# A change to a kernel

A Trainium2 kernel in raw Bass. Each change is traced through the code before it is run; then its result is given, and at the end why.

## The inputs

From the reference program:

~~~python
kernel_name = 'mk_flamingo_gated_d4_seqx_r8_492d82'
~~~

The reference program's inputs, by name, type and shape:

~~~text
x: float32 [4, 512, 128]
ctx_1024: float32 [4, 77, 128]
mask_BxS2_bk0: bool [4, 77]
mask_BxS2_ff1: float32 [4, 77]
mask_Bx1xSxS2_ik1: int32 [4, 1, 512, 77]
g_xattn: float32 [4]
g_ffn: float32 [4]
L0_xattn_ln_x_g: float32 [128]
L0_xattn_ln_x_b: float32 [128]
L0_xattn_ln_l_g: float32 [128]
L0_xattn_ln_l_b: float32 [128]
L0_xattn_q_gamma: float32 [64]
L0_xattn_k_gamma: float32 [64]
L0_xattn_W_q: float32 [128, 128]
L0_xattn_W_kv: float32 [128, 256]
L0_xattn_W_out: float32 [128, 128]
L0_xattn_b_out: float32 [128]
L0_ffn_Wg: float32 [128, 8]
L0_ffn_bg: float32 [8]
L0_ffn_W0: float32 [8, 128, 512]
L0_ffn_b0: float32 [8, 512]
L0_ffn_W1: float32 [8, 128, 512]
L0_ffn_b1: float32 [8, 512]
L0_ffn_W2: float32 [8, 512, 128]
L0_ffn_b2: float32 [8, 128]
L1_xattn_Wq: float32 [128, 128]
L1_xattn_bq: float32 [128]
L1_xattn_Wk: float32 [128, 128]
L1_xattn_bk: float32 [128]
L1_xattn_Wv: float32 [128, 128]
L1_xattn_bv: float32 [128]
L1_xattn_Wo: float32 [128, 128]
L1_xattn_bo: float32 [128]
L1_ffn_router_w: float32 [128, 8]
L1_ffn_router_b: float32 [8]
L1_ffn_w1: float32 [8, 128, 512]
L1_ffn_b1: float32 [8, 512]
L1_ffn_w2: float32 [8, 512, 128]
L1_ffn_b2: float32 [8, 128]
L2_xattn_Wq: float32 [128, 128]
L2_xattn_bq: float32 [128]
L2_xattn_Wk: float32 [128, 128]
L2_xattn_bk: float32 [128]
L2_xattn_Wv: float32 [128, 128]
L2_xattn_bv: float32 [128]
L2_xattn_Wp: float32 [128, 128]
L2_xattn_bp: float32 [128]
L2_ffn_W_fc: float32 [512, 128]
L2_ffn_ln_w: float32 [512]
L2_ffn_ln_b: float32 [512]
L2_ffn_W_proj: float32 [128, 512]
L3_xattn_Wq: float32 [128, 128]
L3_xattn_bq: float32 [128]
L3_xattn_Wk: float32 [128, 128]
L3_xattn_bk: float32 [128]
L3_xattn_Wv: float32 [128, 128]
L3_xattn_bv: float32 [128]
L3_xattn_Wo: float32 [128, 128]
L3_xattn_bo: float32 [128]
L3_ffn_w_gate: float32 [352, 128]
L3_ffn_w_up: float32 [352, 128]
L3_ffn_w_down: float32 [128, 352]
~~~

## The kernel

This version passes the check below. Parts that the changes do not touch are left out, as marked.

~~~python
from contextlib import ExitStack
import numpy as np
import concourse.bass as bass
from concourse import mybir
F32 = mybir.dt.float32
# ... lines 6 to 11 stand in the diff
B, S, D = 4, 512, 128
CTX = 77
P = 128
TB = S // P
NT = B * TB
T = B * S
H0, DH0 = 2, 64
H, DH = 16, 8
E, HID = 8, 512
HC = HID // P
I3 = 352
CAP = 256
# ... lines 24 to 28 left out
WIN = 3
FIRST_HEAD = [min(P * c // CTX, H - WIN) for c in range(RC)]
# ... lines 31 to 36 stand in the diff
COL = {}
for _name, _n in [("lnx_g", 1), ("lnx_b", 1), ("lnl_g", 1), ("lnl_b", 1), ("q_gamma", 1), ("k_gamma", 1),
# ... lines 39 to 43 left out
MAT = {n: i for i, n in enumerate(
    ["wq0", "wk0", "wv0", "wo0", "wq1", "wk1", "wv1", "wo1", "wq2", "wk2", "wv2", "wo2", "wq3", "wk3", "wv3", "wo3",
# ... lines 46 to 57 stand in the diff
        def sem(name):
            return ctx.enter_context(nc.semaphore(name))
        ps = ctx.enter_context(nc.psum_tensor("ps", [P, 8, 512], F32))
        x = sb("x", [P, NT, D])
        cols = sb("cols", [P, NCOL])
        rows = sb("rows", [P, NROW])
# ... lines 64 to 69 left out
        wa = sb("wa", [P, E, HID])
        wb = sb("wb", [P, E, HID])
# ... lines 72 to 78 stand in the diff
        vc0 = sb("vc0", [CTX, B, D])
        kT = sb("kT", [P, 3, B, CTX])
# ... lines 81 to 91 left out
        tg = sb("tg", [P, 8])
# ... lines 93 to 98 left out
        xn = sb("xn", [P, TB, D])
        xnT = sb("xnT", [P, S])
        xnT1 = sb("xnT1", [P, B, S])
# ... lines 102 to 116 left out
        gact = sb("gact", [P, 2, S])
        hg = sb("hg", [P, 2, S])
# ... lines 119 to 130 stand in the diff
        rT = wc[:, 0:5, :, :].rearrange("p a b c -> p (a b c)").rearrange("p (t c q) -> p t c q", t=2, c=RC)
        qT = sb("qT", [P, S])
# ... lines 133 to 148 left out
        def col(name, j=0, p=P):
            a = COL[name][0] + j
            return cols[0:p, a:a + 1]
# ... lines 152 to 154 left out
        def mat(name):
            return mats[:, MAT[name], :]
        ident = mat("ident")
        def bank(k, n=512, p=P):
            return ps[0:p, k, 0:n]
        ld_x = [sem(f"ld_x{b}") for b in range(B)]
        ld_ctx, ld_small, ld_mats = sem("ld_ctx"), sem("ld_small"), sem("ld_mats")
# ... lines 162 to 166 left out
        xn_ready, xT_ready, xnT_ready = sem("xn_ready"), sem("xT_ready"), sem("xnT_ready")
        pre_pe, pre_dve, pre_act, pre_pool = sem("pre_pe"), sem("pre_dve"), sem("pre_act"), sem("pre_pool")
        pre_var, pre_rstd = sem("pre_var"), sem("pre_rstd")
        kbd_ready = sem("kbd_ready")
        out_ready = sem("out_ready")
        a0 = {n: sem("a0_" + n) for n in ["qkv", "qkvc", "ss", "rs", "qkn", "qkT", "qkTc", "s", "mx", "p", "pT",
                                          "pTv", "pTa", "pv", "on", "oT", "oTc", "y"]}
        moe = [{n: sem(f"moe{m}_" + n) for n in ["lg", "top", "e", "cb", "cT", "cTc", "b2", "h", "g", "hg",
# ... lines 175 to 180 stand in the diff
        f3 = {n: sem("f3_" + n) for n in ["h", "t", "u", "q", "T", "Tc", "yt"]}
        block = ctx.enter_context(nc.Block())
        def wait(eng, s, value):
            if isinstance(value, int) and value <= 0:
                return
            eng.wait_ge(s, value)
# ... lines 187 to 206 left out
        def after(s, b, last):
            return (s, b + 1) if not last else (s + 1, 0)
# ... lines 209 to 211 left out
        def _(sp):
# ... lines 213 to 220 left out
            sp.dma_start(e1w1[:, :, :], e1_w1_in).then_inc(ld_moe1, 16)
            sp.dma_start(e1w2[:, :, :, :], e1_w2_in).then_inc(ld_moe1, 16)
            sp.dma_start(raw[:, 0:HID], fc_in).then_inc(ld_late, 16)
            sp.dma_start(raw[:, HID:2 * HID].rearrange("p (c d) -> p c d", c=HC), proj_in).then_inc(ld_late, 16)
            sp.dma_start(raw[:, 2 * HID:2 * HID + 6 * D].rearrange("p (t n) -> p t n", t=2), gu_in)\
# ... lines 226 to 231 stand in the diff
        @block.gpsimd
        def _(pool):
            steps = Steps(pool, pool_step)
            def power(n, ready, done, count, at=0):
                wait(pool, ready, count)
                pool.tensor_tensor(rstd[:, at:at + n], ve[:, at:at + n], mhalf[:, at:at + n], ALU.pow)\
                    .then_inc(done, 1)
            def build_kbd(l, b):
                pool.tensor_tensor(kbd_h[:, bass.ds(b * H, H), :],
                                   kT[:, l - 1, b, :].unsqueeze(1).to_broadcast([P, H, CTX]),
                                   hmask[:, :].unsqueeze(2).to_broadcast([P, H, CTX]), ALU.mult)\
                    .then_inc(kbd_ready, 1)
# ... lines 244 to 249 stand in the diff
            for b in range(B):
# ... lines 251 to 293 left out
            plain(1)
# ... lines 295 to 300 stand in the diff
                power(1, f2["v"], f2["r"], b * TB + (i + 1), at=8 + i)
# ... lines 302 to 314 left out
        def _(pe):
            def transpose_xn(s, b):
                pe.wait_ge(xn_ready, b + (s * B + 1))
                k = b + s * B
                if not (isinstance(k, int) and k == 0):
                    pe.wait_ge(xnT_ready, k)
                for i in range(TB):
                    ins = pe.transpose(ps[:, 7, i * P:(i + 1) * P], xn[:, i, :], ident)
                ins.then_inc(xT_ready, 1)
            def over(main):
                over_batches(pe, None, main)
# ... lines 326 to 443 left out
            def logits(m, b):
                for i in range(TB):
# ... lines 446 to 496 stand in the diff
                if u == 7:
                    pe.wait_ge(lw_dve, 1)
                    pe.matmul(ps[:, 7, 0:2], mat("ones"), small[:, 0, 0:2], start=True, stop=True).then_inc(lw_pe, 1)
# ... lines 500 to 518 left out
                    pe.wait_ge(lw_act, 2)
# ... lines 520 to 526 stand in the diff
                a = att[l]
                def queries(b):
                    pe.wait_ge(xnT_ready, b + (s * B + 1))
                    pe.matmul(bank(7), mat(f"wq{l}"), xnT[:, :], start=True, stop=True).then_inc(a["q"], 1)
# ... lines 531 to 585 left out
            def route1(b, last):
                pe.wait_ge(xnT_ready, b + (3 * B + 1))
                logits(1, b)
                if not last:
# ... lines 590 to 611 stand in the diff
                    pe.wait_ge(xnT_ready, b + (5 * B + 1))
                wait(pe, f2["g"], b * TB + (i - 1))
# ... lines 614 to 670 left out
        def _(act):
            act.dma_start(rows[:, :], rows_in).then_inc(ld_small, 16)
            act.dma_start(cols[:, :], cols_in).then_inc(ld_small, 16)
            act.dma_start(hmask[:, :], hmask_in).then_inc(ld_small, 16)
            act.dma_start(vmask[:, :, :], vmask_in).then_inc(ld_small, 16)
# ... lines 676 to 687 stand in the diff
                else:
                    act.activation(xnT[:, :], bank(7), ACT.Copy).then_inc(xnT_ready, 1)
            def over(main):
                over_batches(act, None, main)
            act.wait_ge(ld_small, 9 * 16)
# ... lines 693 to 712 left out
            for h in range(H0):
                ins = act.activation(kc0[:, h, :, :].rearrange("p b k -> p (b k)"), bank(0, B * CTX), ACT.Copy,
                                     scale=kgam[:, 1 + h:2 + h])
# ... lines 716 to 751 left out
            def copy_oT(b, a):
                act.wait_ge(a["oT"], b + 1)
                act.activation(oT[:, :], bank(4), ACT.Copy).then_inc(a["oTc"], 1)
            copy_xT(0, 0)
# ... lines 756 to 764 stand in the diff
                    for t in range(2):
                        ins = act.activation(guT[:, t, :], ps[:, 6 + t, 0:I3], ACT.Copy)
# ... lines 767 to 772 left out
            def moe0(b, last):
                a = moe[0]
                act.wait_ge(a["top"], b + 1)
# ... lines 776 to 782 stand in the diff
                    if u >= 2:
                        act.wait_ge(a["hg"], b * E * HC + (u - 1))
# ... lines 785 to 788 left out
            def attention(s, l):
                a = att[l]
                scale = DH ** -0.5 if l == 3 else 1.0
# ... lines 792 to 821 left out
            def route1(b, last):
                if not last:
                    copy_xT(3, b + 1)
# ... lines 825 to 842 stand in the diff
                wait(act, f2["T"], b * TB + (i - 1))
                act.activation(gact[:, i % 2, :], bank(i % 2), ACT.Gelu).then_inc(f2["g"], 1)
            def ffn2(b, last):
                for i in range(TB):
                    act.wait_ge(f2["T"], b * TB + (i + 1))
# ... lines 848 to 883 left out
        def _(dve):
# ... lines 885 to 912 left out
            def ln_a(s, b):
                stats(lambda i: tile(b, i), TB).then_inc(ln_var, 1)
            def ln_b(s, b):
# ... lines 916 to 921 stand in the diff
                    steps(ins)
                    stats(lambda i: xn[:, i, :], TB).then_inc(ln0_var, 1)
                    return
                if s == 7:
                    steps(ins)
                    f = xn[:, :, :].rearrange("p a d -> p (a d)")
                    n = TB * D // BLK
                    ins = quantise(f, f, n, qz[:, :], qe[:, :], small[:, 5, 0:n], small[:, 6, 0:n], small[:, 7, 0:n])
                ins.then_inc(xn_ready, 1)
# ... lines 931 to 935 left out
            def over(main):
                over_batches(V, steps, main)
            def residual(b, y, gate, l):
                steps(V.scalar_tensor_tensor(out=xb(b), in0=y.rearrange("p (i d) -> p i d", i=TB), scalar=gate,
                                             in1=xb(b), op0=ALU.mult, op1=ALU.add))
                if l is not None:
                    steps(V.tensor_tensor(xb(b), xb(b), resc[:, l:l + 1, :].to_broadcast([P, TB, D]), ALU.add))
# ... lines 943 to 949 left out
                ins = V.tensor_scalar(acc[:, l - 1, :], mat("ones"), col(f"bv{l}"), None, ALU.mult)
# ... lines 951 to 1058 left out
            ln_b(0, 0)
            ln_c(0)
# ... lines 1061 to 1074 stand in the diff
                    V.wait_ge(a["b2"], b + 1)
                    steps(V.tensor_copy(acc[:, :, :].rearrange("p i d -> p (i d)"), bank(6)))
                for u in range(nu):
# ... lines 1078 to 1099 stand in the diff
                steps(V.tensor_tensor(small[:, 1, 0:TB * E].rearrange("p (i e) -> p i e", e=E),
# ... lines 1101 to 1103 left out
            def moe0(b, last):
# ... lines 1105 to 1118 left out
                iota = row("iota").unsqueeze(1).to_broadcast([P, TB, E])
                ix = small[:, 5, 0:2 * TB].rearrange("p (i k) -> p i k", k=2)
# ... lines 1121 to 1125 left out
                    ins = V.tensor_tensor(t[k], t[k], small[:, 7 + k, 0:TB].unsqueeze(2).to_broadcast([P, TB, E]),
                                          ALU.mult)
# ... lines 1128 to 1134 stand in the diff
                    V.wait_ge(ld_late, 64)
                    V.tensor_reduce(small[:, 0, 0:2], w, AX.X, ALU.add, apply_absolute_value=True).then_inc(lw_dve, 1)
# ... lines 1137 to 1149 left out
                        ins = V.tensor_scalar(osb[:, c, :], mat("ones"), col("ln_b", c), None, ALU.mult)
# ... lines 1151 to 1164 left out
            def attention(s, l):
# ... lines 1166 to 1183 left out
                                V.sem_inc(a["sb"], 1)
# ... lines 1185 to 1224 left out
                V.sem_inc(a["x"], 1)
# ... lines 1226 to 1228 left out
            def route1(b, last):
# ... lines 1230 to 1241 stand in the diff
                steps(V.reciprocal(small[:, 6, 0:TB], small[:, 5, 0:TB]))
                steps(V.tensor_tensor(sc1[:, bass.ds(b * TB, TB), :], ex,
# ... lines 1244 to 1286 stand in the diff
                steps(V.bn_stats(st2[:, i, :], gact[:, i % 2, :]))
                steps(V.bn_aggr(mv2[:, i, :], st2[:, i, :]))
                V.tensor_scalar(ve[:, 8 + i:9 + i], mv2[:, i, 1:2], LN_EPS, None, ALU.add).then_inc(f2["v"], 1)
# ... lines 1290 to 1332 left out
def constants():
    ident = np.eye(P, dtype=np.float32)
    ones = np.ones((P, P), np.float32)
    lower = np.triu(np.ones((P, P), np.float32), 1)
# ... lines 1337 to 1342 left out
def lay_out(a):
    ident, ones, lower, hmask, vmask = constants()
    n = {k: np.asarray(v) for k, v in a.items()}
    c = {
        "lnx_g": n["L0_xattn_ln_x_g"], "lnx_b": n["L0_xattn_ln_x_b"], "lnl_g": n["L0_xattn_ln_l_g"],
        "lnl_b": n["L0_xattn_ln_l_b"], "q_gamma": np.tile(n["L0_xattn_q_gamma"], H0),
        "k_gamma": np.tile(n["L0_xattn_k_gamma"], H0), "ln_w": n["L2_ffn_ln_w"], "ln_b": n["L2_ffn_ln_b"],
# ... lines 1350 to 1361 left out
        m[f"w{k}3"] = n[f"L3_xattn_W{k}"]
# ... lines 1363 to 1369 stand in the diff
    gu = np.stack([np.pad(n[f"L3_ffn_w_{k}"], pad).reshape(3, P, D).transpose(1, 0, 2).reshape(P, 3 * D)
                   for k in ("gate", "up")], 1)
    return {
        "x": n["x"].reshape(B, TB, P, D).transpose(0, 2, 1, 3),
        "ctx": n["ctx_1024"].transpose(1, 0, 2),
        "mask0": np.tile(n["mask_BxS2_bk0"].reshape(1, -1), (P, 1)),
        "mask3": n["mask_Bx1xSxS2_ik1"].reshape(B, TB, P, CTX).transpose(2, 0, 1, 3).reshape(P, NT, CTX),
        "cols": cols, "rows": rows, "mats": mats, "hmask": hmask, "vmask": vmask,
        "wr": np.concatenate([n["L0_ffn_Wg"], n["L1_ffn_router_w"]], 1),
# ... lines 1379 to 1384 stand in the diff
def kernel(**inputs):
# ... lines 1386 to 1388 left out
    arrays = {f"{k}_dram": np.ascontiguousarray(v) for k, v in lay_out(inputs).items()}
# ... lines 1390 to 1395 stand in the diff
~~~

## The check

Each version is built for the chip and then run in the instruction-level simulator with its race detector on. The run must end, and the outputs must be finite and agree with the reference within bounds. A version can fail by a data race, a semaphore race, a deadlock, NaN or inf, wrong values, a read of memory that it has not written, or a refusal by the build. The simulator fills memory that was never written with NaN and refuses most reads of bytes that still belong to an earlier tile.

## Change 1, to the kernel above

~~~diff
--- before.py
+++ after.py
@@ -6,6 +6,7 @@
 U32 = mybir.dt.uint32
 I32 = mybir.dt.int32
 U8 = mybir.dt.uint8
+BF16 = mybir.dt.bfloat16
 ALU = mybir.AluOpType
 ACT = mybir.ActivationFunctionType
 AX = mybir.AxisListType
@@ -31,6 +32,8 @@
 CHUNK_ROWS = [min(P, ROWS - P * c) for c in range(RC)]
 NEG = -3.4028234663852886e38
 BITS = 30
+SLOT_TILES = CAP // P
+NV = 5
 VW = WIN * (DH + 1)
 BLK = 16
 C3 = [(0, 128), (128, 128), (256, 96)]
@@ -46,12 +49,12 @@
      "ident", "ones", "lower"])}
 ROW = {}
 for _name, _n in [("bo0", D), ("bo1", D), ("bo2", D), ("bo3", D), ("g", 8), ("bg", E), ("br", E), ("iota", E),
-                  ("mask1", B * CTX)]:
+                  ("mask1", B * CTX), ("slots", CAP)]:
     ROW[_name] = (max([a + n for a, n in ROW.values()], default=0), _n)
 NROW = max(a + n for a, n in ROW.values())
 def flamingo_kernel(nc, x_in, ctx_in, mask0_in, mask3_in, cols_in, rows_in, mats_in, hmask_in, vmask_in, wr_in,
                     e0_w0_in, e0_w1_in, e0_w2_in, e0_b2_in, e1_w1_in, e1_w2_in, e1_b2_in,
-                    fc_in, proj_in, gu_in, down_in, out):
+                    ids_in, fc_in, proj_in, gu_in, down_in, xn_rows, y_rows, out):
     with ExitStack() as ctx:
         def sb(name, shape, dt=F32):
             return ctx.enter_context(nc.sbuf_tensor(name, shape, dt))
@@ -72,7 +75,7 @@
         wc = sb("wc", [P, E, HC, D])
         e1w1 = sb("e1w1", [P, E, HID])
         e1w2 = sb("e1w2", [P, E, HC, D])
-        b2s = sb("b2s", [E, 2, D])
+        b2s = sb("b2s", [E, D])
         ctxs = sb("ctxs", [CTX, B, D])
         ctxT = sb("ctxT", [P, B, CTX])
         kc0 = sb("kc0", [P, H0, B, CTX])
@@ -119,12 +122,29 @@
         small = sb("small", [P, 12, 32])
         eqs = sb("eqs", [P, NT * E])
         gts = sb("gts", [P, NT * E])
-        thr = sb("thr", [P, 4, E], U32)
+        thr = sb("thr", [P, 10, E], U32)
         idx8 = sb("idx8", [P, TB, 8], U32)
         top8 = sb("top8", [P, TB, 8])
         comb = sb("comb", [P, TB, E])
         combT = sb("combT", [E, S])
         acc = sb("acc", [P, TB, D])
+        xg = xnT1[:, :, :].rearrange("p b (i d) -> p (b i) d", i=TB)
+        wa_f = wa[:, :, :].rearrange("p e n -> p (e n)")
+        onehot = wb[:, :, :].rearrange("p e n -> p (e n)").bitcast(BF16)\
+            .rearrange("p (t j n) -> p t j n", t=2, j=NT)
+        y_slots = wa_f[:, 0:E * CAP].rearrange("p (n d) -> p n d", d=D)
+        xgT = wa_f[:, E * CAP:E * CAP + 2 * CAP].rearrange("p (t n) -> p t n", t=2)
+        b2_row = wa_f[0:1, E * CAP + 2 * CAP:E * CAP + 2 * CAP + E * D]
+        hid = wc[:, 0:4, :, :].rearrange("p a b c -> p (a b c)").rearrange("p (t c n) -> p t c n", t=2, c=HC)
+        y_load = wc[:, 4:8, :, :].rearrange("p a b c -> p (a b) c")
+        reach = wa_f[:, 0:3 * NT * E].rearrange("p (k e t) -> p k e t", k=3, e=E)
+        ids = sb("ids", [P, NT, 2])
+        spare = wa_f[:, E * CAP + 2 * CAP + E * D:]
+        slot = spare[:, 0:NT * E].rearrange("p (t e) -> p t e", e=E)
+        known = spare[:, NT * E:NT * E + NT * E * NV // 2].bitcast(BF16).rearrange("p (t e v) -> p t e v", e=E, v=NV)
+        iota_s = sb("iota_s", [P, CAP], BF16)
+        slot_row = sb("slot_row", [P, E, SLOT_TILES], U32)
+        slot_w = sb("slot_w", [P, E, SLOT_TILES])
         sc1 = sb("sc1", [P, NT, E])
         wsel = sb("wsel", [P, NT, E])
         sc_sb = wb[:, 0:6, :].rearrange("p a b -> p (a b)")[:, 0:2 * ROWS].rearrange("p (t r) -> p t r", t=2)
@@ -175,6 +195,10 @@
                                                  "y", "acc"]} for m in range(2)]
         att = [None] + [{n: sem(f"att{l}_" + n) for n in ["q", "qc", "s", "sb", "mx", "sub", "t", "p", "pv", "on",
                                                           "oT", "oTc", "y", "x"]} for l in (1, 2, 3)]
+        x1 = {n: sem("x1_" + n) for n in ["rows", "zero", "b2", "oh", "iv", "ix", "T", "Tc", "h", "hr", "y", "ys",
+                                          "added"]}
+        x1_got = [sem(f"x1_got{k}") for k in range(2)]
+        ld_y = [sem(f"ld_y{b}") for b in range(B)]
         tk_cnt, tk_tot, tk_eq, tk_rank, tk_done = (sem("tk_" + n) for n in ["cnt", "tot", "eq", "rank", "done"])
         lw_dve, lw_pe, lw_act = sem("lw_dve"), sem("lw_pe"), sem("lw_act")
         f2 = {n: sem("f2_" + n) for n in ["h", "g", "v", "r", "n", "T", "Tc", "yt"]}
@@ -226,6 +250,16 @@
                 .then_inc(ld_late, 16)
             sp.dma_start(oT[:, 0:I3], down_in).then_inc(ld_late, 16)
             for b in range(B):
+                sp.wait_ge(xn_ready, 3 * B + b + 1)
+                sp.dma_start(xn_rows[b * S:(b + 1) * S, :].rearrange("(i p) d -> p i d", p=P), xn[:, :, :])\
+                    .then_inc(x1["rows"], 16)
+                if b == 0:
+                    sp.dma_start(b2_row, e1_b2_in.rearrange("(a e) d -> a (e d)", a=1)).then_inc(x1["b2"], 16)
+            sp.wait_ge(x1["added"], E * SLOT_TILES * 16)
+            for b in range(B):
+                sp.dma_start(y_load[:, b * TB:(b + 1) * TB, :],
+                             y_rows[b * S:(b + 1) * S, :].rearrange("(i p) d -> p i d", p=P)).then_inc(ld_y[b], 16)
+            for b in range(B):
                 sp.wait_ge(out_ready, b + 1)
                 sp.dma_start(out[b], x[:, TB * b:TB * b + TB, :]).then_inc(stored, 16)
             sp.wait_ge(stored, 16 * B)
@@ -244,6 +278,9 @@
             def ln(s, b):
                 power(TB, ln_var, ln_rstd, s * B + b + 1)
             steps(pool.memset(mhalf[:, :], -0.5))
+            steps(pool.memset(hg[:, 0, 0:D], 0.0))
+            pool.dma_start(y_rows.rearrange("(t p) d -> p t d", p=P), hg[:, 0:1, 0:D].to_broadcast([P, NT, D]))\
+                .then_inc(x1["zero"], 16)
             pool.memset(ve[:, :], 1.0).then_inc(pre_pool, 1)
             pool.memset(kbd[:, B * ROWS:], 0.0)
             pool.wait_ge(pre_act, 2)
@@ -295,6 +332,26 @@
             attention(2, 1)
             with pool.Fori(0, B - 1) as b:
                 ln(3, b + 1)
+            pool.wait_ge(x1["rows"], B * 16)
+            pool.wait_ge(x1["zero"], 16)
+            def fetch(e):
+                pool.wait_ge(x1["ix"], e + 1)
+                wait(pool, x1["T"], e - 1)
+                for j in range(SLOT_TILES):
+                    at = bass.IndirectOffsetOnAxis(ap=slot_row[:, e, j:j + 1], axis=0)
+                    pool.indirect_dma_start(xg[:, e * SLOT_TILES + j, :], None, xn_rows[:, :], at)\
+                        .then_inc(x1_got[e % 2], 16)
+            fetch(0)
+            fetch(1)
+            for e in range(E):
+                if e + 2 < E:
+                    fetch(e + 2)
+                pool.wait_ge(x1["ys"], e + 1)
+                wait(pool, x1["added"], e * SLOT_TILES * 16)
+                for j in range(SLOT_TILES):
+                    at = bass.IndirectOffsetOnAxis(ap=slot_row[:, e, j:j + 1], axis=0)
+                    pool.indirect_dma_start(y_rows[:, :], at, y_slots[:, e * SLOT_TILES + j, :], None,
+                                            compute_op=ALU.add).then_inc(x1["added"], 16)
             ln(4, 0)
             attention(4, 2)
             def hidden(b, i):
@@ -446,51 +503,43 @@
                     ins = pe.matmul(ps[:, 6, i * E:(i + 1) * E], xnT[:, i * P:(i + 1) * P], wr[:, m * E:(m + 1) * E],
                                     start=True, stop=True)
                 ins.then_inc(moe[m]["lg"], 1)
-            def experts(m, b, last):
-                a = moe[m]
+            def experts(b, last):
+                a = moe[0]
                 nu = E * HC
-                w_up, w_dn, src = (wa, wc, xnT) if m == 0 else (e1w1, e1w2, None)
-                rhs = xnT[:, :] if m == 0 else xnT1[:, bass.ds(b, 1), :].rearrange("p a s -> p (a s)")
                 def up(u):
                     e, c = u // HC, u % HC
                     if u >= 2:
                         pe.wait_ge(a["hg"], b * nu + (u - 1))
-                    ins = pe.matmul(bank(u % 2), w_up[:, e, c * P:(c + 1) * P], rhs, start=True, stop=True)
-                    if m == 0:
-                        ins = pe.matmul(bank(2 + u % 2), wb[:, e, c * P:(c + 1) * P], rhs, start=True, stop=True)
-                    ins.then_inc(a["h"], 1)
+                    pe.matmul(bank(u % 2), wa[:, e, c * P:(c + 1) * P], xnT[:, :], start=True, stop=True)
+                    pe.matmul(bank(2 + u % 2), wb[:, e, c * P:(c + 1) * P], xnT[:, :], start=True, stop=True)\
+                        .then_inc(a["h"], 1)
                 def bias_rows():
                     pe.wait_ge(a["cb"], b + 1)
-                    src_w = comb
                     for i in range(TB):
                         ins = pe.transpose(ps[0:E, 6, i * P:(i + 1) * P], comb[:, i, :], ident)
                     ins.then_inc(a["cT"], 1)
                     pe.wait_ge(a["cTc"], b + 1)
                     for i in range(TB):
-                        ins = pe.matmul(ps[:, 6, i * P:(i + 1) * P], combT[:, i * P:(i + 1) * P], b2s[:, m, :],
+                        ins = pe.matmul(ps[:, 6, i * P:(i + 1) * P], combT[:, i * P:(i + 1) * P], b2s[:, :],
                                         start=True, stop=True)
                     ins.then_inc(a["b2"], 1)
                 up(0)
-                if m == 1:
-                    pe.wait_ge(a["cb"], b + 1)
                 for u in range(nu):
                     e, c = u // HC, u % HC
                     if u + 1 < nu:
                         up(u + 1)
                     if u == 3:
                         bias_rows()
-                    if m == 0 and last:
+                    if last:
                         late_weights(u)
-                    if u == nu - 2 and m == 0:
+                    if u == nu - 2:
                         transpose_xn(*after(1, b, last))
-                    if u == nu - 2 and m == 1 and last:
-                        transpose_xn(4, 0)
                     pe.wait_ge(a["hg"], b * nu + (u + 1))
                     if c == 0 and e >= 2:
                         pe.wait_ge(a["acc"], b * E + (e - 1))
                     for i in range(TB):
                         ins = pe.matmul(ps[:, 4 + e % 2, i * P:(i + 1) * P], hg[:, u % 2, i * P:(i + 1) * P],
-                                        w_dn[:, e, c, :], start=(c == 0 and i == 0), stop=(c == HC - 1),
+                                        wc[:, e, c, :], start=(c == 0 and i == 0), stop=(c == HC - 1),
                                         skip_group_check=True)
                     ins.then_inc(a["y"], 1)
             def late_weights(u):
@@ -520,7 +569,7 @@
             def moe0(b, last):
                 pe.wait_ge(xnT_ready, b + (B + 1))
                 logits(0, b)
-                experts(0, b, last)
+                experts(b, last)
             pe.wait_ge(ld_moe0, 48)
             over(moe0)
             def attention(s, l):
@@ -590,22 +639,65 @@
                     transpose_xn(3, b + 1)
                 pe.wait_ge(moe[1]["top"], b + 1)
             over(route1)
-            with pe.Fori(0, BITS) as k:
+            with pe.Fori(0, BITS // 2) as k:
                 pe.wait_ge(tk_cnt, k + 1)
-                pe.matmul(ps[:, 0, 0:E], mat("ones"), small[:, 2, 0:E], start=True, stop=True).then_inc(tk_tot, 1)
+                pe.matmul(ps[:, 0, 0:3 * E], mat("ones"), small[:, 2, 0:3 * E], start=True, stop=True)\
+                    .then_inc(tk_tot, 1)
             pe.wait_ge(tk_eq, 1)
             pe.matmul(ps[:, 0, 0:E], mat("ones"), small[:, 2, 0:E], start=True, stop=True).then_inc(tk_tot, 1)
-            pe.matmul(ps[:, 1, 0:NT * E], mat("lower"), eqs[:, 0:NT * E], start=True, stop=False,
-                      skip_group_check=True)
-            for k in range(1, NT):
-                ins = pe.matmul(ps[:, 1, k * E:NT * E], mat("ones"), eqs[:, 0:(NT - k) * E], start=False,
-                                stop=(k == NT - 1), skip_group_check=True)
-            ins.then_inc(tk_rank, 1)
+            def ranks(k, chosen):
+                pe.matmul(ps[:, k, 0:NT * E], mat("lower"), chosen(0, NT * E), start=True, stop=False,
+                          skip_group_check=True)
+                for t in range(1, NT):
+                    ins = pe.matmul(ps[:, k, t * E:NT * E], mat("ones"), chosen(0, (NT - t) * E), start=False,
+                                    stop=(t == NT - 1), skip_group_check=True)
+                ins.then_inc(tk_rank, 1)
+            ranks(1, lambda a, b: eqs[:, a:b])
+            pe.wait_ge(tk_done, 1)
+            ranks(2, lambda a, b: eqs[:, a:b])
+            def by_slot(e):
+                pe.wait_ge(x1["oh"], e + 1)
+                for j in range(SLOT_TILES):
+                    for t in range(NT):
+                        ins = pe.matmul(ps[:, 6, j * NV:(j + 1) * NV], onehot[:, e % 2, t, j * P:(j + 1) * P],
+                                        known[:, t, e, :], start=(t == 0), stop=(t == NT - 1))
+                ins.then_inc(x1["iv"], 1)
+            def up1(e):
+                pe.wait_ge(x1["Tc"], e + 1)
+                wait(pe, x1["hr"], e - 1)
+                for c in range(HC):
+                    ins = pe.matmul(ps[:, 2 * (e % 2) + c // 2, c % 2 * CAP:(c % 2 + 1) * CAP],
+                                    e1w1[:, e, c * P:(c + 1) * P], xgT[:, e % 2, :], start=True, stop=True)
+                ins.then_inc(x1["h"], 1)
+            def down1(e):
+                pe.wait_ge(x1["hr"], e + 1)
+                wait(pe, x1["ys"], e - 1)
+                for j in range(SLOT_TILES):
+                    o = ps[:, 4 + e % 2, j * D:(j + 1) * D]
+                    pe.matmul(o, mat("ones")[0:1, :], b2_row[:, e * D:(e + 1) * D], start=True, stop=False)
+                    for c in range(HC):
+                        ins = pe.matmul(o, hid[:, e % 2, c, j * P:(j + 1) * P], e1w2[:, e, c, :], start=False,
+                                        stop=(c == HC - 1))
+                ins.then_inc(x1["y"], 1)
+            by_slot(0)
+            pe.wait_ge(x1["ix"], 1)
+            by_slot(1)
             pe.wait_ge(ld_moe1, 32)
-            pe.wait_ge(tk_done, 1)
-            def moe1(b, last):
-                experts(1, b, last)
-            over(moe1)
+            pe.wait_ge(x1["b2"], 16)
+            for e in range(E):
+                pe.wait_ge(x1_got[e % 2], (e // 2 + 1) * SLOT_TILES * 16)
+                wait(pe, x1["Tc"], e)
+                for j in range(SLOT_TILES):
+                    ins = pe.transpose(ps[:, 7, j * P:(j + 1) * P], xg[:, e * SLOT_TILES + j, :], ident)
+                ins.then_inc(x1["T"], 1)
+                if e >= 1:
+                    down1(e - 1)
+                if e + 2 < E:
+                    pe.wait_ge(x1["ix"], e + 2)
+                    by_slot(e + 2)
+                up1(e)
+            down1(E - 1)
+            transpose_xn(4, 0)
             attention(4, 2)
             def up2(b, i):
                 if i == 0:
@@ -676,12 +768,10 @@
             act.dma_start(mask0[:, :], mask0_in).then_inc(ld_small, 16)
             act.dma_start(mask3[:, :, :], mask3_in).then_inc(ld_small, 16)
             act.dma_start(wr[:, :], wr_in).then_inc(ld_small, 16)
-            act.dma_start(b2s[:, 0, :], e0_b2_in).then_inc(ld_small, 16)
-            act.dma_start(b2s[:, 1, :], e1_b2_in).then_inc(ld_small, 16)
+            act.dma_start(b2s[:, :], e0_b2_in).then_inc(ld_small, 16)
+            act.dma_start(ids[:, :, :], ids_in).then_inc(ld_small, 16)
             def copy_xT(s, b):
                 act.wait_ge(xT_ready, b + (s * B + 1))
-                if s == 3:
-                    act.activation(xnT1[:, bass.ds(b, 1), :].rearrange("p a s -> p (a s)"), bank(7), ACT.Copy)
                 if s == 0:
                     act.activation(xnT[:, :], bank(7), ACT.Identity, bias=col("lnl_b"), scale=col("lnl_g"))\
                         .then_inc(xnT_ready, 1)
@@ -756,9 +846,9 @@
             for i in range(TB):
                 copy_qkv(0, i, i)
             over(att0)
-            def copy_combT(m, b):
-                act.wait_ge(moe[m]["cT"], b + 1)
-                act.activation(combT[:, :], ps[0:E, 6, :], ACT.Copy).then_inc(moe[m]["cTc"], 1)
+            def copy_combT(b):
+                act.wait_ge(moe[0]["cT"], b + 1)
+                act.activation(combT[:, :], ps[0:E, 6, :], ACT.Copy).then_inc(moe[0]["cTc"], 1)
             def late_weights(u):
                 if u == 22:
                     act.wait_ge(lw_pe, 3)
@@ -776,7 +866,7 @@
                 act.activation(small[:, 4, 0:TB], small[:, 3, 0:TB], ACT.Exp).then_inc(a["e"], 1)
                 for u in range(E * HC):
                     if u == 3:
-                        copy_combT(0, b)
+                        copy_combT(b)
                     if last:
                         late_weights(u)
                     act.wait_ge(a["h"], b * E * HC + (u + 1))
@@ -825,18 +915,18 @@
                 act.wait_ge(moe[1]["top"], b + 1)
                 act.activation(small[:, 4, 0:TB * E], small[:, 3, 0:TB * E], ACT.Exp).then_inc(moe[1]["e"], 1)
             over(route1)
-            def moe1(b, last):
-                a = moe[1]
-                for u in range(E * HC):
-                    if u == 3:
-                        copy_combT(1, b)
-                    act.wait_ge(a["h"], b * E * HC + (u + 1))
-                    if u >= 2:
-                        act.wait_ge(a["y"], b * E * HC + (u - 1))
-                    act.activation(hg[:, u % 2, :], bank(u % 2), ACT.Relu, bias=col("c1", u)).then_inc(a["hg"], 1)
-                if last:
-                    copy_xT(4, 0)
-            over(moe1)
+            for e in range(E):
+                act.wait_ge(x1["T"], e + 1)
+                wait(act, x1["h"], e - 1)
+                act.activation(xgT[:, e % 2, :], bank(7, CAP), ACT.Copy).then_inc(x1["Tc"], 1)
+                act.wait_ge(x1["h"], e + 1)
+                wait(act, x1["y"], e - 1)
+                for c in range(HC):
+                    ins = act.activation(hid[:, e % 2, c, :],
+                                         ps[:, 2 * (e % 2) + c // 2, c % 2 * CAP:(c % 2 + 1) * CAP], ACT.Relu,
+                                         bias=col("c1", e * HC + c))
+                ins.then_inc(x1["hr"], 1)
+            copy_xT(4, 0)
             attention(4, 2)
             def gelu(b, i):
                 act.wait_ge(f2["h"], b * TB + (i + 1))
@@ -916,6 +1006,8 @@
                 k = b + s * B
                 V.wait_ge(ln_rstd, k + 1)
                 wait(V, xT_ready, k)
+                if s == 3:
+                    wait(V, x1["rows"], b * 16)
                 for i in range(TB):
                     ins = center(xn[:, i, :], tile(b, i), i)
                 if s == 0:
@@ -1061,14 +1153,14 @@
             lengths(0)
             scale_qk(0)
             over(att0)
-            def combine(m, b, last, w):
-                a = moe[m]
+            def combine(b, last):
+                a = moe[0]
                 nu = E * HC
                 def gather(e):
                     V.wait_ge(a["y"], b * nu + (e * HC + HC))
                     for i in range(TB):
                         ins = V.scalar_tensor_tensor(out=acc[:, i, :], in0=ps[:, 4 + e % 2, i * P:(i + 1) * P],
-                                                     scalar=w(i, e), in1=acc[:, i, :], op0=ALU.mult, op1=ALU.add)
+                                                     scalar=comb[:, i, e:e + 1], in1=acc[:, i, :], op0=ALU.mult, op1=ALU.add)
                     steps(ins)
                     V.sem_inc(a["acc"], 1)
                 def start():
@@ -1078,22 +1170,21 @@
                     e, c = u // HC, u % HC
                     if u == 4:
                         start()
-                    if u == 12 and (m == 0 or last):
-                        ln_a(*(after(1, b, last) if m == 0 else (4, 0)))
-                    if u == 14 and (m == 0 or last):
-                        ln_b(*(after(1, b, last) if m == 0 else (4, 0)))
-                    if m == 0 and last:
+                    if u == 12:
+                        ln_a(*after(1, b, last))
+                    if u == 14:
+                        ln_b(*after(1, b, last))
+                    if last:
                         late_weights(u)
-                    if m == 0:
-                        V.wait_ge(a["g"], b * nu + (u + 1))
-                        if u >= 2:
-                            V.wait_ge(a["y"], b * nu + (u - 1))
-                        V.scalar_tensor_tensor(out=hg[:, u % 2, :], in0=bank(u % 2), scalar=col("b0", u),
-                                               in1=gact[:, u % 2, :], op0=ALU.add, op1=ALU.mult).then_inc(a["hg"], 1)
+                    V.wait_ge(a["g"], b * nu + (u + 1))
+                    if u >= 2:
+                        V.wait_ge(a["y"], b * nu + (u - 1))
+                    V.scalar_tensor_tensor(out=hg[:, u % 2, :], in0=bank(u % 2), scalar=col("b0", u),
+                                           in1=gact[:, u % 2, :], op0=ALU.add, op1=ALU.mult).then_inc(a["hg"], 1)
                     if c == 1 and e >= 1:
                         gather(e - 1)
                 gather(E - 1)
-                residual(b, acc[:, :, :].rearrange("p i d -> p (i d)"), tg[:, 4 + m:5 + m], None)
+                residual(b, acc[:, :, :].rearrange("p i d -> p (i d)"), tg[:, 4:5], None)
             def logits(m, b):
                 V.wait_ge(moe[m]["lg"], b + 1)
                 r = row("bg" if m == 0 else "br")
@@ -1128,7 +1219,8 @@
                 steps(ins)
                 V.tensor_tensor(comb[:, :, :], t[0], t[1], ALU.add).then_inc(a["cb"], 1)
                 V.wait_ge(a["cb"], b + 1)
-                combine(0, b, last, lambda i, e: comb[:, i, e:e + 1])
+                combine(b, last)
+            V.wait_ge(x1["zero"], 16)
             def late_weights(u):
                 w = raw[:, 0:2 * HID].rearrange("p (t n) -> p t n", t=2)
                 if u == 6:
@@ -1230,12 +1322,13 @@
                 a = moe[1]
                 if not last:
                     ln_a(3, b + 1)
-                    ln_b(3, b + 1)
                 lg = logits(1, b)
                 steps(V.tensor_reduce(small[:, 2, 0:TB], lg, AX.X, ALU.max))
                 V.tensor_tensor(small[:, 3, 0:TB * E].rearrange("p (i e) -> p i e", e=E), lg,
                                 small[:, 2, 0:TB].unsqueeze(2).to_broadcast([P, TB, E]), ALU.subtract)\
                     .then_inc(a["top"], 1)
+                if not last:
+                    ln_b(3, b + 1)
                 V.wait_ge(a["e"], b + 1)
                 ex = small[:, 4, 0:TB * E].rearrange("p (i e) -> p i e", e=E)
                 steps(V.tensor_reduce(small[:, 5, 0:TB], ex, AX.X, ALU.add))
@@ -1244,43 +1337,90 @@
                                       small[:, 6, 0:TB].unsqueeze(2).to_broadcast([P, TB, E]), ALU.mult))
             over(route1)
             sc_e = sc1[:, :, :].rearrange("p t e -> p e t")
-            reach = eqs[:, 0:NT * E].rearrange("p (e t) -> p e t", e=E)
-            V.memset(thr[:, 0, 0:E], 0)
-            steps(V.memset(thr[:, 1, 0:E], 1 << (BITS - 1)))
+            best, bits, tries, enough = thr[:, 0:1, :], thr[:, 1:4, :], thr[:, 4:7, :], thr[:, 7:10, :]
+            V.memset(best, 0)
+            for n in range(3):
+                ins = V.memset(bits[:, n, :], (n + 1) << (BITS - 2))
+            steps(ins)
             steps.restart()
-            with V.Fori(0, BITS) as k:
+            with V.Fori(0, BITS // 2) as k:
                 steps.restart()
-                steps(V.tensor_tensor(thr[:, 2, 0:E], thr[:, 0, 0:E], thr[:, 1, 0:E], ALU.bitwise_or))
-                steps(V.tensor_tensor(reach, sc_e, thr[:, 2, 0:E].bitcast(F32).unsqueeze(2).to_broadcast([P, E, NT]),
+                steps(V.tensor_tensor(tries, best.to_broadcast([P, 3, E]), bits, ALU.bitwise_or))
+                for n in range(3):
+                    ins = V.tensor_tensor(reach[:, n, :, :], sc_e,
+                                          tries[:, n, :].bitcast(F32).unsqueeze(2).to_broadcast([P, E, NT]),
+                                          ALU.is_ge)
+                steps(ins)
+                V.tensor_reduce(small[:, 2, 0:3 * E].rearrange("p (k e) -> p k e", e=E), reach, AX.X, ALU.add)\
+                    .then_inc(tk_cnt, 1)
+                steps(V.tensor_scalar(bits, bits, 2, None, ALU.logical_shift_right))
+                V.wait_ge(tk_tot, k + 1)
+                steps(V.tensor_scalar(enough, bank(0, 3 * E).rearrange("p (k e) -> p k e", e=E), float(CAP), None,
                                       ALU.is_ge))
-                V.tensor_reduce(small[:, 2, 0:E], reach, AX.X, ALU.add).then_inc(tk_cnt, 1)
-                steps(V.tensor_scalar(thr[:, 1, 0:E], thr[:, 1, 0:E], 1, None, ALU.logical_shift_right))
-                V.wait_ge(tk_tot, k + 1)
-                steps(V.tensor_scalar(thr[:, 3, 0:E], bank(0, E), float(CAP), None, ALU.is_ge))
-                steps(V.copy_predicated(thr[:, 0, 0:E], thr[:, 3, 0:E], thr[:, 2, 0:E]))
+                for n in range(3):
+                    steps(V.copy_predicated(best[:, 0, :], enough[:, n, :], tries[:, n, :]))
             steps.restart()
             above = gts[:, :].rearrange("p (t e) -> p t e", e=E)
             equal = eqs[:, :].rearrange("p (t e) -> p t e", e=E)
-            cut = thr[:, 0, 0:E].bitcast(F32).unsqueeze(1).to_broadcast([P, NT, E])
+            cut = best[:, 0, :].bitcast(F32).unsqueeze(1).to_broadcast([P, NT, E])
             V.tensor_tensor(above, sc1[:, :, :], cut, ALU.is_gt)
             steps(V.tensor_tensor(equal, sc1[:, :, :], cut, ALU.is_equal))
             V.tensor_reduce(small[:, 2, 0:E], gts[:, :].rearrange("p (t e) -> p e t", e=E), AX.X, ALU.add)\
                 .then_inc(tk_eq, 1)
-            V.wait_ge(tk_tot, BITS + 1)
+            V.tensor_copy(iota_s[:, :], rows[:, ROW["slots"][0]:ROW["slots"][0] + CAP])
+            V.tensor_copy(known[:, :, :, 0:2], ids[:, :, :].unsqueeze(2).to_broadcast([P, NT, E, 2]))
+            steps(V.tensor_copy(known[:, :, :, 2], sc1[:, :, :]))
+            steps(V.tensor_tensor(slot[:, :, :], sc1[:, :, :], known[:, :, :, 2], ALU.subtract))
+            steps(V.tensor_copy(known[:, :, :, 3], slot[:, :, :]))
+            steps(V.tensor_tensor(known[:, :, :, 4], slot[:, :, :], known[:, :, :, 3], ALU.subtract))
+            V.wait_ge(tk_tot, BITS // 2 + 1)
             steps(V.tensor_scalar(small[:, 3, 0:E], bank(0, E), -1.0, float(CAP), ALU.mult, ALU.add))
             V.wait_ge(tk_rank, 1)
-            rank = wsel[:, :, :]
-            steps(V.tensor_tensor(rank, bank(1, NT * E).rearrange("p (t e) -> p t e", e=E),
+            chosen = wsel[:, :, :]
+            steps(V.tensor_tensor(chosen, bank(1, NT * E).rearrange("p (t e) -> p t e", e=E),
                                   small[:, 3, 0:E].unsqueeze(1).to_broadcast([P, NT, E]), ALU.is_lt))
-            steps(V.tensor_tensor(rank, rank, equal, ALU.mult))
-            steps(V.tensor_tensor(rank, rank, above, ALU.add))
-            steps(V.tensor_tensor(rank, rank, sc1[:, :, :], ALU.mult))
-            V.sem_inc(tk_done, 1)
-            def moe1(b, last):
-                V.tensor_copy(comb[:, :, :], wsel[:, bass.ds(b * TB, TB), :]).then_inc(moe[1]["cb"], 1)
-                V.wait_ge(moe[1]["cb"], b + 1)
-                combine(1, b, last, lambda i, e: comb[:, i, e:e + 1])
-            over(moe1)
+            steps(V.tensor_tensor(chosen, chosen, equal, ALU.mult))
+            V.tensor_tensor(equal, chosen, above, ALU.add).then_inc(tk_done, 1)
+            V.wait_ge(tk_done, 1)
+            steps(V.tensor_scalar(slot[:, :, :], equal, -float(2 * T), float(2 * T), ALU.mult, ALU.add))
+            V.wait_ge(tk_rank, 2)
+            steps(V.tensor_tensor(slot[:, :, :], slot[:, :, :], bank(2, NT * E).rearrange("p (t e) -> p t e", e=E),
+                                  ALU.add))
+            def onehots(e):
+                wait(V, x1["iv"], e - 1)
+                for t in range(NT):
+                    ins = V.tensor_scalar(onehot[:, e % 2, t, :], iota_s[:, :], slot[:, t, e:e + 1], None,
+                                          ALU.is_equal)
+                ins.then_inc(x1["oh"], 1)
+            def scale(e):
+                V.wait_ge(x1["y"], e + 1)
+                for j in range(SLOT_TILES):
+                    ins = V.tensor_scalar(y_slots[:, e * SLOT_TILES + j, :], ps[:, 4 + e % 2, j * D:(j + 1) * D],
+                                          slot_w[:, e, j:j + 1], None, ALU.mult)
+                ins.then_inc(x1["ys"], 1)
+            onehots(0)
+            onehots(1)
+            for e in range(E):
+                V.wait_ge(x1["iv"], e + 1)
+                v = ps[:, 6, 0:SLOT_TILES * NV].rearrange("p (j v) -> p j v", v=NV)
+                steps(V.tensor_copy(small[:, 4, 0:SLOT_TILES * NV].rearrange("p (j v) -> p j v", v=NV), v))
+                v = small[:, 4, 0:SLOT_TILES * NV].rearrange("p (j v) -> p j v", v=NV)
+                steps(V.scalar_tensor_tensor(out=small[:, 5, 0:SLOT_TILES], in0=v[:, :, 0], scalar=float(P),
+                                             in1=v[:, :, 1], op0=ALU.mult, op1=ALU.add))
+                V.tensor_reduce(slot_w[:, e, :], v[:, :, 2:NV], AX.X, ALU.add)
+                steps(V.tensor_copy(slot_row[:, e, :], small[:, 5, 0:SLOT_TILES]))
+                V.sem_inc(x1["ix"], 1)
+                if e + 2 < E:
+                    onehots(e + 2)
+                if e >= 1:
+                    scale(e - 1)
+            scale(E - 1)
+            for b in range(B):
+                V.wait_ge(ld_y[b], 16)
+                residual(b, y_load[:, b * TB:(b + 1) * TB, :].rearrange("p i d -> p (i d)"), tg[:, 5:6], None)
+                if b == 0:
+                    ln_a(4, 0)
+                    ln_b(4, 0)
             attention(4, 2)
             def hidden(b, i):
                 V.wait_ge(f2["g"], b * TB + (i + 1))
@@ -1363,7 +1503,8 @@
     mats = np.stack([m[k] for k in MAT], 1)
     r = {"bo0": n["L0_xattn_b_out"], "bo1": n["L1_xattn_bo"], "bo2": n["L2_xattn_bp"], "bo3": n["L3_xattn_bo"],
          "g": np.concatenate([n["g_xattn"], n["g_ffn"]]), "bg": n["L0_ffn_bg"], "br": n["L1_ffn_router_b"],
-         "iota": np.arange(E, dtype=np.float32), "mask1": n["mask_BxS2_ff1"].reshape(-1)}
+         "iota": np.arange(E, dtype=np.float32), "mask1": n["mask_BxS2_ff1"].reshape(-1),
+         "slots": np.arange(CAP, dtype=np.float32)}
     rows = np.tile(np.concatenate([r[k] for k in ROW])[None, :], (P, 1))
     by_chunk = lambda w: w.reshape(E, HC, P, D).transpose(2, 0, 1, 3)
     pad = ((0, 3 * P - I3), (0, 0))
@@ -1379,6 +1520,7 @@
         "e0_w0": n["L0_ffn_W0"].transpose(1, 0, 2), "e0_w1": n["L0_ffn_W1"].transpose(1, 0, 2),
         "e0_w2": by_chunk(n["L0_ffn_W2"]), "e0_b2": n["L0_ffn_b2"],
         "e1_w1": n["L1_ffn_w1"].transpose(1, 0, 2), "e1_w2": by_chunk(n["L1_ffn_w2"]), "e1_b2": n["L1_ffn_b2"],
+        "ids": np.stack(np.broadcast_arrays(np.arange(NT)[None, :], np.arange(P)[:, None]), 2).astype(np.float32),
         "fc": n["L2_ffn_W_fc"].T, "proj": n["L2_ffn_W_proj"].T.reshape(HC, P, D).transpose(1, 0, 2),
         "gu": gu, "down": n["L3_ffn_w_down"],
     }
@@ -1390,6 +1532,7 @@
     args = [nc.dram_tensor(k, v.shape, mybir.dt.from_np(v.dtype), kind="ExternalInput").ap()
             for k, v in arrays.items()]
     out = nc.dram_tensor("out_dram", (B, P, TB, D), F32, kind="ExternalOutput").ap()
-    flamingo_kernel(nc, *args, out)
+    scratch = [nc.dram_tensor(k, (T, D), F32).ap() for k in ("xn_rows", "y_rows")]
+    flamingo_kernel(nc, *args, *scratch, out)
     result = run_bass_kernel_spmd(nc, [arrays], core_ids=[0]).results[0]["out_dram"]
     return result.reshape(B, P, TB, D).transpose(0, 2, 1, 3).reshape(B, S, D)
~~~

### Trace

1. The hunks, in order.
   - BF16, SLOT_TILES = 2, NV = 5 and a "slots" row of 256 are added. The signature gains `ids_in`, `xn_rows` and `y_rows`.
   - `b2s` becomes [E, D] and `thr` becomes [P,10,E]. Views over `xnT1`, `wa`, `wb` and `wc` appear, with new tiles `ids`, `iota_s`, `slot_row`, `slot_w`.
   - Semaphores `x1`, `x1_got`, `ld_y` are added.
   - SP stores xn rows, loads `b2_row`, then loads `y_load`.
   - Pool zeroes `y_rows` through `hg`, gathers, and scatter-adds.
   - PE: dense `experts` serves layer 0 only; a 15-trip search, two `ranks`, `by_slot`, `up1`, `down1` follow.
   - ACT swaps one DMA and runs a new expert loop.
   - DVE: `ln_b` waits on rows, `route1` is reordered, and the search, slots, one-hots, scaling and residuals are new.
   - Host: `ids`, `slots`, two DRAM scratch tensors.

2. View sizes. `wa_f` has 8*512 = 4096 floats. `y_slots` is 0..2048, `xgT` 2048..2560, `b2_row` 2560..3584, `spare` 3584..4096. In `spare`, `slot` takes 128 and `known` 16*8*5/2 = 320, so 448 of 512. `onehot` is 2*16*256 = 8192 bf16, exactly the 4096 floats of `wb`. `hid` is 2*4*256 = 2048, exactly `wc[:, 0:4]`. `y_load` is 16*128, exactly `wc[:, 4:8]`. `reach` is 384 floats under `y_slots`, and its last use is before `scale(0)`. Nothing overlaps while live. SBUF growth is about 1.5 KiB per partition; the total cannot be formed from the printed lines.

3. Are old readers of these bytes finished? `wa` is read by PE in moe0. SP writes `b2_row` after `xn_ready` 13, which DVE raises long after combining moe0. `rT` (wc 0:5) and `sc_sb` (wb 0:6) belong to attention; layer 1 of attention closes before route1, and the next attention follows the DVE residuals. Any further alias in omitted lines cannot be judged.

4. Zeroing. Pool sets `hg[:, 0, 0:D]` under `steps`, then DMAs it broadcast to `y_rows`. A repeated source is permitted. DVE overwrites `hg` only after `V.wait_ge(x1["zero"], 16)`, which precedes moe0; Pool waits on the same semaphore before any scatter. The rows of `y_rows` are all covered: 16 tiles of 128.

5. Row store. SP waits xn_ready 3B+b+1 = 13, 14, 15, 16 and reads `xn`. Does DVE overwrite `xn` early? `ln_b(3, b)` waits rows >= b*16, so b=1 needs 16 and b=3 needs 48. The last store is not waited for by `ln_b(4,0)` directly, but Pool waits rows 64 before fetching, and DVE reaches `ln_b(4,0)` only after `ld_y[0]`, which depends on all scatters. That chain orders it. Only one store is in flight at a time, so the shared count is sound.

6. Does the reordered route1 hang? DVE needs `lg`, which PE raises before `transpose_xn(3, b+1)`. DVE raises `top`, then does `ln_b`. ACT first waits xT_ready for b+1: PE needs xn_ready, given by `ln_b` after `top`. ACT then does exp, and DVE waits `e`. No cycle. ACT rewrites `xnT` after a transpose issued behind the logits matmuls, and matmuls complete in program order.

7. Search. Bits start at 1, 2, 3 << 28 and shift by 2; trip 14 tries 1, 2, 3. Thirty bits in 15 trips. Counts are monotone, so the three `copy_predicated` in order leave the largest passing try. `tk_tot` is 15 after the loop, 16 after the equality matmul, matching `BITS // 2 + 1`. `small[:, 2, 0:24]` is rewritten only after tk_tot, and bank 0 only after the stepped read.

8. Slots. DVE waits tk_rank 1 before overwriting `eqs` through `equal`, and PE waits tk_done 1 before `ranks(2)`. Ties are cut by rank below CAP minus the number above, so exactly 256 tokens have distinct slots 0..255; others get 4096 or more. Slot numbers to 255, t to 15 and p to 127 are exact in bf16. The score is split into three bf16 parts, which recovers fp32 closely. `slot` serves as scratch for the split before it gets slot numbers, in stepped order.

9. `by_slot`. bf16 stationary and moving operands go to fp32 bank 6. The j=1 start clears bits over the bank, but j=0 is already closed; the Trainium skill's PSUM page says only bits are cleared, not data. `by_slot(1)` waits ix 1, `by_slot(e+2)` waits ix e+2, so DVE has copied the earlier values. One-hot buffer e%2 is rewritten after iv e-1. Each DVE instruction takes at most one PSUM input.

10. The expert loop by hand. DVE e=0: iv 1, ix 1, onehots(2). e=1: iv 2, ix 2, onehots(3), waits y 1. PE e=0: got[0] = 32, T 1, ix 2, by_slot(2), up1(0). PE e=1: got[1] = 32, T 2, down1(0) gives y 1, then waits ix 3; DVE has scaled expert 0 and, with iv 3 set, gives ix 3. Pool fetch(2) needs ix 3 and T 1, then scatter 0 needs ys 1. Middle e=4: PE needs got[0] = 96 from fetch(4), issued once ix 5, T 3 and the scatter of 1 are reached; ix 5 needs iv 5 from `by_slot(4)` in PE trip 2 and scale(2) only after it. Last e=7: no by_slot, down1(6), up1(7), then down1(7); DVE ends with scale(7). No cycle.

11. Could a shared DMA semaphore pass early? `x1_got[e % 2]` gets 32 per expert. fetch(e+2) waits T >= e+1, after PE passed that expert's full count, so no later increments mix. `added` is waited at e*32, everything issued so far, and SP waits 256.

12. Buffers in the loop. xgT[e%2] is rewritten after h e-1, hid after y e-1, banks 0..3 after hr e-1, banks 4 and 5 after ys e-1, bank 7 after Tc e. K=1 bias matmul uses partition 0 of both operands, and PE waits x1["b2"] 16.

13. Do two scatters of one expert race? They run unordered on `y_rows`. The DMA page warns that accumulates on the same bytes lose additions, but distinct slots give distinct tokens, so rows differ; experts are separated by `added`. A detector that took the whole tensor as written would object; the printed lines do not tell.

14. Tail. `y_load` row b*512 + i*128 + p matches t*128 + p. DVE waits `ld_y[b]`, Pool `ln(4, 0)` follows its scatters, PE and ACT then take `transpose_xn(4, 0)` and `copy_xT(4, 0)` at counts 17. ACT still issues nine small loads for `9 * 16`. Argument order matches the dict: ids after e1_b2.

15. Weighing. No certain fault was found. The riskiest access is the paired indirect accumulate into `y_rows`, closed by the distinct slots and `wait(pool, x1["added"], e * SLOT_TILES * 16)`. What remains is the detector's view of that pair and hidden aliases. The forecast is that the version passes.

Verdict before the run: it passes the check (chance of passing: 82 in 100).

### Result

The version passed the check.

## Why change 1 passed

A near version deadlocked:

~~~text
DeadlockException: Deadlock detected!
simulate(): machine quiescent with 16 timeline(s) still parked — deadlock:
  core 0 I-2457: parked on SemWait { wait: SyncWait { sync_type: semaphore, id: 218, ant_name: Some("x1_ix"), wait_mode: sem_ge_imm, wait_value: Some(3), wait_reg: None }, receive_overhead_ns: 12 }
  core 0 I-279: parked on SemWait { wait: SyncWait { sync_type: semaphore, id: 218, ant_name: Some("x1_ix"), wait_mode: sem_ge_imm, wait_value: Some(3), wait_reg: None }, receive_overhead_ns: 8 }
[cut]
~~~

From that version to this one (the hunks that bear on the fault; 11 others are left out):

~~~diff
--- before.py
+++ after.py
@@ -694,7 +686,4 @@
             pe.wait_ge(x1["b2"], 16)
             for e in range(E):
-                if e + 2 < E:
-                    pe.wait_ge(x1["ix"], e + 2)
-                    by_slot(e + 2)
                 pe.wait_ge(x1_got[e % 2], (e // 2 + 1) * SLOT_TILES * 16)
                 wait(pe, x1["Tc"], e)
@@ -704,4 +693,7 @@
                 if e >= 1:
                     down1(e - 1)
+                if e + 2 < E:
+                    pe.wait_ge(x1["ix"], e + 2)
+                    by_slot(e + 2)
                 up1(e)
             down1(E - 1)
~~~

The place most easily broken is the order inside the PE expert loop. In trip 1, DVE has raised `x1["ix"]` to 2. It then runs `scale(0)`, whose `V.wait_ge(x1["y"], e + 1)` with e = 0 needs y 1. DVE gives ix 3 only in its next trip. The y increment comes from `down1(0)`, which PE runs in trip 1.

The passing version places `down1(e - 1)` before `pe.wait_ge(x1["ix"], e + 2)`. So y 1 is produced first, DVE moves on, and ix 3 arrives.

The near version waited for ix e + 2 at the top of the trip. PE therefore asked for ix 3 before issuing `down1(0)`, while DVE held ix 3 behind y 1, a two-engine cycle. The message fits: I-2457 and I-279 are both parked on `x1_ix` with value 3. The engines are not printed; likely they are PE's loop wait and Pool's `fetch(2)`. DVE's wait on y is probably among the cut lines.

The rule comes from the code: each engine runs its own stream in order, and a wait must not precede the work that lets its setter proceed. The 11 other differing hunks are not printed.

On a chip. No chip run of this version is shown, and a pass in the simulator leaves that open.

The trace in hindsight. Step 10 decided it: it walks trip 1 with `down1(0)` giving y 1 before the ix 3 wait, the order the near version lacked. One clause there is false: "ix 5 needs iv 5 from `by_slot(4)` in PE trip 2 and scale(2) only after it". DVE runs `scale(2)` in its trip 3, before ix 5 in trip 4; it is scale(3) that follows ix 5. No cycle results, since PE runs `down1(2)` in trip 3 before waiting for ix 5.

Step 15 ranked the scatter pair riskiest rather than this ordering. The pass settles step 13's doubt about the detector on that pair, in the simulator alone. Step 3's further aliases and step 2's space total rested on left-out lines; the run showed no fault there.

To carry over. When a loop is software-pipelined across engines, write out for one early trip what each engine must issue before each wait, and check that a prefetch wait for a later item does not stand before the work the other engine needs to reach its increment.
